# A change to a kernel

A Trainium2 kernel in raw Bass. Each change is traced through the code before it is run; then its result is given, and at the end why.

## The inputs

From the reference program:

~~~python
kernel_name = 'mk_gnn_resnorm_d1_gnn_r8_4009f9'
~~~

The reference program's inputs, by name, type and shape:

~~~text
x: float32 [12500, 128]
src: int32 [200000]
dst: int32 [200000]
L0_gnn_c1_wl: float32 [128, 128]
L0_gnn_c1_bl: float32 [128]
L0_gnn_c1_wr: float32 [128, 128]
L0_gnn_c1_br: float32 [128]
L0_gnn_c1_att: float32 [4, 32]
L0_gnn_c1_bias: float32 [128]
L0_gnn_c2_wl: float32 [128, 128]
L0_gnn_c2_bl: float32 [128]
L0_gnn_c2_wr: float32 [128, 128]
L0_gnn_c2_br: float32 [128]
L0_gnn_c2_att: float32 [4, 32]
L0_gnn_c2_bias: float32 [128]
L0_gnn_f1_w1: float32 [128, 512]
L0_gnn_f1_b1: float32 [512]
L0_gnn_f1_w2: float32 [512, 128]
L0_gnn_f1_b2: float32 [128]
L0_gnn_f2_w1: float32 [128, 512]
L0_gnn_f2_b1: float32 [512]
L0_gnn_f2_w2: float32 [512, 128]
L0_gnn_f2_b2: float32 [128]
L0_gnn_ln1_g: float32 [128]
L0_gnn_ln1_b: float32 [128]
L0_gnn_ln2_g: float32 [128]
L0_gnn_ln2_b: float32 [128]
~~~

## The kernel

This version passes the check below. Parts that the changes do not touch are left out, as marked.

~~~python
from contextlib import ExitStack
import concourse.bass as bass
from concourse import mybir
F32 = mybir.dt.float32
BF16 = mybir.dt.bfloat16
I32 = mybir.dt.int32
I16 = mybir.dt.int16
ALU = mybir.AluOpType
ACT = mybir.ActivationFunctionType
AX_X = mybir.AxisListType.X
DVE = mybir.EngineType.DVE
PE = mybir.EngineType.PE
P = 128
N = 12500
D = 128
H, C = 4, 32
F = 512
E = 200000
TILES = -(-N // P)
NP = TILES * P
CHUNKS = -(-E // P)
# ... lines 22 to 25 left out
Q = 4
NQ = G // Q
W = D + H
RING = 3
BIG = 1.0e30
RESET = -1.0e38
EPS = 1e-5
SLOPE = 0.2
SLOT = G + 1
BT = 7
BATCHES = TILES // BT
FB = F // P
assert STEPS >= CHUNKS + TILES - 1 and GROUPS * G == STEPS and BATCHES * BT == TILES
def wait(eng, sem, value):
    if isinstance(value, int) and value <= 0:
        return
    eng.wait_ge(sem, value)
def hold(eng, sem, value, passed):
    wait(eng, sem, value)
    eng.sem_inc(passed, 1)
def build(nc, a, out):
    top = ExitStack()
    with top:
        def sb(name, shape, dt):
            return top.enter_context(nc.sbuf_tensor(name, shape, dt))
        def sem(name):
            return top.enter_context(nc.semaphore(name))
        xl_table = nc.dram_tensor("xl_table", [NP, D], F32).ap()
# ... lines 54 to 58 left out
        m["sums"] = sb("sums", [P, TILES * W], F32)
# ... lines 60 to 62 left out
        m["ident"] = sb("ident", [P, P], F32)
        m["ident16"] = sb("ident16", [P, P], BF16)
        m["iota_row"] = sb("iota_row", [P, P], BF16)
        m["wproj"] = sb("wproj", [P, 2 * D], F32)
        m["bproj"] = sb("bproj", [P, 2 * D], F32)
# ... lines 68 to 78 left out
        self.work, self.at = work, 0
    def take(self, columns, dt=F32):
        size = {F32: 4, I32: 4, BF16: 2, I16: 2}[dt]
        words = -(-columns * size // 4)
        v = self.work[:, self.at:self.at + words]
        self.at += words
        assert self.at <= self.work.shape[1], self.at
        return v if dt == F32 else v.bitcast(dt)[:, 0:columns]
def prepare(nc, a, m, flag_rows, tile_of_step, tile_offsets):
    ctx = ExitStack()
    with ctx:
        def sem(name):
            return ctx.enter_context(nc.semaphore("p_" + name))
        area = Area(m["work"])
# ... lines 93 to 97 left out
        before = area.take(CHUNKS)
# ... lines 99 to 108 left out
        area2.at = prep2
# ... lines 110 to 120 left out
        turned, moved, rows_out, flags_out, v = sem("turned"), sem("moved"), sem("rows_out"), sem("flags_out"), sem("v")
# ... lines 122 to 124 left out
        def _(sp):
# ... lines 126 to 128 left out
            sp.wait_ge(tiles_out, 16)
            sp.dma_start(tiles_b, tile_of_step.rearrange("k p -> (k p)").partition_broadcast(P)).then_inc(tiles_in, 16)
            sp.wait_ge(rows_out, 1)
            sp.dma_start(tile_offsets.rearrange("a b -> (a b)").partition_broadcast(1), trow[0:1, :]).then_inc(flags_out, 16)
            sp.wait_ge(tables, 1)
            sp.dma_start(flag_rows.rearrange("(k p) f -> p k f", p=P),
                         flags.rearrange("p (k f) -> p k f", k=SB)).then_inc(flags_out, 16)
            sp.wait_ge(flags_out, 32)
        @block.gpsimd
        def _(pool):
# ... lines 139 to 141 left out
            nc.gpsimd.memset(m["ident"][:, :], 0.0).then_inc(ident0, 1)
# ... lines 143 to 146 left out
            for k in range(SB):
                for rows, name in ((src_i, "src_chunks"), (dst_i, "dst_chunks")):
                    nc.gpsimd.indirect_dma_start(
                        out=rows[:, k * P:(k + 1) * P], out_offset=None, in_=a[name],
                        in_offset=bass.IndirectOffsetOnAxis(ap=chunk_idx[:, k:k + 1], axis=0)).then_inc(gathered, 16)
            pool.wait_ge(gathered, 32 * SB)
        @block.vector
        def _(dve):
            n = [0]
            def link(ins):
                n[0] += 1
                ins.then_inc(v, 1)
                dve.wait_ge(v, n[0])
# ... lines 160 to 186 left out
            nc.vector.tensor_scalar(trow[0:1, STEPS + 2:2 * STEPS + 2], tiles_b[0:1, :], float(W), None,
                                    ALU.mult).then_inc(rows_out, 1)
# ... lines 189 to 200 left out
            nc.vector.tensor_scalar(f4[:, :, 0, :], f4[:, :, 0, :], RESET, None, ALU.mult).then_inc(tables, 1)
            nc.vector.tensor_copy(dloc_f[:, 0:1], dloc_f[:, 0:1]).then_inc(turned, 1)
            for k in range(SB):
# ... lines 204 to 206 left out
                nc.vector.tensor_copy(m["dloc"][:, c], ps[k % 2][:, P:2 * P]).then_inc(turned, 1)
        @block.tensor
        def _(pe):
            pe.wait_ge(ident0, 2)
            pe.wait_ge(stair, 1)
            nc.tensor.transpose(ps[0][0:SB, 0:P], tile_of, m["ident"][:, :]).then_inc(tT, 1)
            pe.wait_ge(tC, 1)
            for k in range(SB):
                pe.wait_ge(turned, max(1, k))
                c = slice(k * P, (k + 1) * P)
                nc.tensor.transpose(ps[k % 2][:, 0:P], src_f[:, c], m["ident"][:, :])
                nc.tensor.transpose(ps[k % 2][:, P:2 * P], dloc_f[:, c], m["ident"][:, :]).then_inc(moved, 1)
def load_projection(sp, a, m, layer, sem):
    c = f"c{layer}_"
    sp.dma_start(m["wproj"][:, 0:D], a[c + "wl"]).then_inc(sem, 16)
    sp.dma_start(m["wproj"][:, D:2 * D], a[c + "wr"]).then_inc(sem, 16)
    sp.dma_start(m["bproj"][:, 0:D], a[c + "bl"].partition_broadcast(P)).then_inc(sem, 16)
    sp.dma_start(m["bproj"][:, D:2 * D], a[c + "br"].partition_broadcast(P)).then_inc(sem, 16)
    for h in range(H):
        sp.dma_start(m["att"][h * C:(h + 1) * C, (h + 1) * G - 1:(h + 1) * G],
                     a[c + "att"][h * C:(h + 1) * C, :]).then_inc(sem, 16)
# ... lines 228 to 230 left out
def project_input(nc, a, m, xl_table):
    ctx = ExitStack()
    with ctx:
        def sem(name):
            return ctx.enter_context(nc.semaphore("i_" + name))
        area = Area(m["work"])
        xT = [area.take(BT * P) for _ in range(2)]
        both = [area.take(BT * 2 * D) for _ in range(2)]
        ps = [ctx.enter_context(nc.psum_tensor(f"i_ps{i}", [P, 512], F32)) for i in range(2)]
        w_in, x_in, att0 = sem("w_in"), [sem("x_in0"), sem("x_in1")], sem("att0")
        made, added, hi, mid, rest1, low, stored, both_free = (
            sem(s) for s in ("made", "added", "hi", "mid", "rest1", "low", "stored", "both_free"))
        block = ctx.enter_context(nc.Block())
        x3 = parts_view(m)
        @block.sync
        def _(sp):
            sp.wait_ge(att0, 1)
            load_projection(sp, a, m, 1, w_in)
            with sp.Fori(0, BATCHES // 2) as it:
                for b in range(2):
                    k = it * 2 + b
                    sp.wait_ge(made, k * BT + BT)
                    sp.dma_start(xT[b], a["xT"][:, bass.ds(k * (BT * P), BT * P)]).then_inc(x_in[b], 16)
        @block.gpsimd
        def _(pool):
            nc.gpsimd.memset(m["att"][:, :], 0.0).then_inc(att0, 1)
            with pool.Fori(0, BATCHES // 2) as it:
                for b in range(2):
                    k = it * 2 + b
                    pool.wait_ge(added, k * BT + (BT + 2))
                    pool.dma_start(xl_table[bass.ds(k * (BT * P), BT * P), :].rearrange("(t p) d -> p t d", p=P),
                                   both[b].rearrange("p (t d) -> p t d", t=BT)[:, :, 0:D]).then_inc(stored, 16)
                    pool.wait_ge(stored, k * 16 + 16)
                    pool.sem_inc(both_free, 1)
        @block.tensor
        def _(pe):
            pe.sem_inc(made, 2 * BT)
            pe.wait_ge(w_in, 16 * (4 + H))
            with pe.Fori(0, BATCHES // 2) as it:
                for b in range(2):
                    k = it * 2 + b
                    pe.wait_ge(x_in[b], it * 16 + 16)
                    for j in range(BT):
                        pe.wait_ge(added, k * BT + (j + 1))
                        nc.tensor.matmul(ps[(b * BT + j) % 2][:, 0:2 * D], xT[b][:, j * P:(j + 1) * P],
                                         m["wproj"][:, :], start=True, stop=True).then_inc(made, 1)
        @block.vector
        def _(dve):
            dve.sem_inc(added, 2)
            dve.sem_inc(both_free, 2)
            dve.sem_inc(low, 2)
            with dve.Fori(0, BATCHES // 2) as it:
                for b in range(2):
                    k = it * 2 + b
                    b3 = both[b].rearrange("p (t d) -> p t d", t=BT)
                    for j in range(BT):
                        dve.wait_ge(made, k * BT + (j + 1 + 2 * BT))
                        if j == 0:
                            dve.wait_ge(both_free, k + 1)
                            dve.wait_ge(low, k + 1)
                        nc.vector.tensor_tensor(b3[:, j, :], ps[(b * BT + j) % 2][:, 0:2 * D], m["bproj"][:, :],
                                                ALU.add).then_inc(added, 1)
                    rest = b3[:, :, D:2 * D]
                    tiles = bass.ds(k * BT, BT)
                    dve.wait_ge(hi, k + 1)
                    nc.vector.tensor_tensor(rest, rest, x3[:, tiles, 0, :], ALU.subtract).then_inc(rest1, 1)
                    dve.wait_ge(mid, k + 1)
                    nc.vector.tensor_tensor(x3[:, tiles, 2, :], rest, x3[:, tiles, 1, :], ALU.subtract).then_inc(low, 1)
        @block.scalar
        def _(act):
            with act.Fori(0, BATCHES // 2) as it:
                for b in range(2):
                    k = it * 2 + b
                    rest = both[b].rearrange("p (t d) -> p t d", t=BT)[:, :, D:2 * D]
                    tiles = bass.ds(k * BT, BT)
                    act.wait_ge(added, k * BT + (BT + 2))
                    nc.scalar.copy(x3[:, tiles, 0, :], rest).then_inc(hi, 1)
                    act.wait_ge(rest1, k + 1)
                    nc.scalar.copy(x3[:, tiles, 1, :], rest).then_inc(mid, 1)
def edges(nc, a, m, layer, xl_table, flag_rows, tile_offsets):
    ctx = ExitStack()
    with ctx:
        sems = []
        def sem(name):
            sems.append(nc.alloc_semaphore(f"e{layer}_{name}"))
            return sems[-1]
        def pb(name):
            return ctx.enter_context(nc.psum_tensor(f"e{layer}_{name}", [P, 512], F32))
        area = Area(m["work"])
# ... lines 320 to 338 left out
        rest = area.take(H * G)
# ... lines 340 to 351 left out
        gathered = [[sem(f"gathered{b}_{q}") for q in range(NQ)] for b in range(RING)]
        control = [sem(f"control{b}") for b in range(RING)]
        idx_ready = sem("idx_ready")
        sel_built, selT_turned, selT_made = sem("sel_built"), sem("selT_turned"), sem("selT_made")
        z_summed, z_scaled, z_rect, z_scored = sem("z_summed"), sem("z_scaled"), sem("z_rect"), sem("z_scored")
        scores_kept, last_made, last_turned = sem("scores_kept"), sem("last_made"), sem("last_turned")
        last_split, sel32_made = sem("last_split"), sem("sel32_made")
        found_made, mx_made, mx_picked, chain = sem("found_made"), sem("mx_made"), sem("mx_picked"), sem("chain")
        grow_in, grown, diff_made, weights = sem("grow_in"), sem("grown"), sem("diff_made"), sem("weights")
        messages, summed, folded, zeroed = sem("messages"), sem("summed"), sem("folded"), sem("zeroed")
        passed, scanned, reset_made = sem("passed"), sem("scanned"), sem("reset_made")
        LEAD = 6
        CHAIN = 15
# ... lines 365 to 387 left out
        def _(sp):
            def load(g, r, b):
                wait(sp, folded, g * FOLDS + (1 - 3) * FOLDS)
                for k in range(H + 1):
                    sp.dma_start(flags[b][k * G:(k + 1) * G, :],
                                 flag_rows[bass.ds(g * G, G), :]).then_inc(control[b], 16)
# ... lines 394 to 399 left out
        def _(pool):
            def gather(g, r, b):
                hold(pool, idx_ready, g + 1, passed)
                for s in range(G):
# ... lines 404 to 409 left out
                    ).then_inc(gathered[b][s // Q], 16)
            over_groups(pool, gather, 3, GROUPS)
        @block.tensor
        def _(pe):
            ident = m["ident"]
            ident16 = m["ident16"]
            def turn_sel(g, b, half):
                n = g * 2 + half
                pe.wait_ge(sel_built, g * G + (half + 1) * (G // 2))
                wait(pe, selT_made, n)
# ... lines 420 to 423 left out
            def sum_z(g, r, b, q, tiles):
# ... lines 425 to 427 left out
                wait(pe, z_rect, n - 1)
                for k in range(Q):
                    s = q * Q + k
                    zs = z_ps[q % 2][:, k * P:(k + 1) * P]
                    nc.tensor.matmul(zs, xg[b][:, s, 0:D], ident[:, :], is_transpose=True, start=True, stop=False)
                    for i in range(3):
                        last_i = nc.tensor.matmul(zs, m["xr3"][:, bass.ds(tiles[s % (G // 2)] + i * D, D)], selT[b][:, s, :],
                                                  start=False, stop=(i == 2))
                last_i.then_inc(z_summed, 1)
            def score(g, q):
                n = g * NQ + q
                pe.wait_ge(z_rect, n + 1)
                for k in range(Q):
                    s = q * Q + k
# ... lines 442 to 445 left out
            def weigh(g, b, p):
# ... lines 447 to 449 left out
                wait(pe, folded, g * FOLDS + (2 * p - 3) if p >= 3 else (g - 1) * FOLDS + (G - 3 + 2 * p))
                for s in (2 * p, 2 * p + 1):
                    i = nc.tensor.matmul(o_ps[(b * (G // 2) + p) % 3][:, (s % 2) * W:(s % 2 + 1) * W], sel32[:, s, :],
                                         xg[b][:, s, :], start=True, stop=True)
                i.then_inc(summed, 1)
            def load_tiles(g, r, b, half):
                hold(pe, control[b], r * CONTROL + CONTROL, passed)
                _, tiles = nc.values_load_multi_w_load_instructions(
                    offs[b][0:1, 1 + half * (G // 2):1 + (half + 1) * (G // 2)], engines=(PE,), min_val=0,
                    max_val=(TILES - 1) * 3 * D,
                    skip_runtime_bounds_check_because="the tile is held below TILES")
                return tiles
            def body(g, r, b, new=True, old=True, ahead=True):
                h, c = g - 1, (b + RING - 1) % RING
                g1, r1, b1 = g + 1, r + (b + 1) // RING, (b + 1) % RING
                if old:
                    pe.wait_ge(last_split, h + 1)
                    for s in range(G):
                        cols = slice(s * 3 * (H + 1), (s + 1) * 3 * (H + 1))
                        i = nc.tensor.matmul(seen_ps[:, cols], sel[c][:, s, :], last3[:, cols],
                                             start=True, stop=True)
                    i.then_inc(found_made, 1)
                if new:
                    tiles = load_tiles(g, r, b, 1)
                    sum_z(g, r, b, 2, tiles)
                    score(g, 1)
                if ahead:
                    turn_sel(g1, b1, 0)
                if old:
                    pe.wait_ge(scores_kept, h + 1)
                    hold(pe, mx_made, h + 1, passed)
                    nc.tensor.transpose(scoresT_ps, scores[0:G * H, :], ident[0:G * H, 0:G * H])
                    for s in range(G):
                        i = nc.tensor.matmul(mx_ps[:, s * 3 * H:(s + 1) * 3 * H], selT[c][:, s, :],
                                             mx3[:, s * 3 * H:(s + 1) * 3 * H], start=True, stop=True)
                    i.then_inc(mx_picked, 1)
                if new:
                    sum_z(g, r, b, 3, tiles)
                if ahead:
                    tiles = load_tiles(g1, r1, b1, 0)
                if new:
                    score(g, 2)
# ... lines 492 to 500 stand in the diff
                if new:
                    pe.wait_ge(last_made, g + 1)
                    nc.tensor.transpose(lastT_ps, last[0:G * (H + 1), :], ident[0:G * (H + 1), 0:G * (H + 1)]
                                        ).then_inc(last_turned, 1)
                if ahead:
                    turn_sel(g1, b1, 1)
                    pe.wait_ge(scores_kept, g + 1)
                    score(g1, 0)
            tiles = load_tiles(0, 0, 0, 0)
            turn_sel(0, 0, 0)
            for q in range(2):
                sum_z(0, 0, 0, q, tiles)
            turn_sel(0, 0, 1)
            score(0, 0)
            over_iterations(pe, body)
        @block.scalar
        def _(act):
            def make_idx(g, b):
                nc.scalar.copy(idx[b], m["srcs"][:, bass.ds(g * G, G)]).then_inc(idx_ready, 1)
            def keep_selT(g, b, half):
                act.wait_ge(selT_turned, g * 2 + (half + 1))
                nc.scalar.copy(selT[b][:, half * (G // 2):(half + 1) * (G // 2), :],
                               t_ps[:, :].rearrange("p (s e) -> p s e", e=P)).then_inc(selT_made, 1)
            def scale_z(g, q):
                n = g * NQ + q
                act.wait_ge(z_summed, n + 1)
                wait(act, z_scored, n - 1)
                nc.scalar.activation(z[q % 2], z_ps[q % 2][:, :], ACT.Copy, scale=SLOPE).then_inc(z_scaled, 1)
            def widen_sel(g, b, q):
                wait(act, summed, (g - 1) * (G // 2) + 2 * (q + 1))
                nc.scalar.copy(sel32[:, q * Q:(q + 1) * Q, :], sel[b][:, q * Q:(q + 1) * Q, :]
                               ).then_inc(sel32_made, 1)
            def body(g, r, b, new=True, old=True, ahead=True):
                h, c = g - 1, (b + RING - 1) % RING
                g1, b1 = g + 1, (b + 1) % RING
                if ahead:
                    make_idx(g + 2, (b + 2) % RING)
                if old:
                    widen_sel(h, c, 0)
                    widen_sel(h, c, 1)
                if new:
                    scale_z(g, 2)
                if ahead:
                    keep_selT(g1, b1, 0)
                if old:
                    act.wait_ge(grow_in, h + 1)
                    nc.scalar.activation(grow[:, H:2 * H], grow[:, 0:H], ACT.Exp).then_inc(grown, 1)
                    act.wait_ge(diff_made, h + 1)
                    nc.scalar.activation(xg[c][:, :, D:W], diff.rearrange("p (s h) -> p s h", h=H),
                                         ACT.Exp).then_inc(weights, 1)
                if new:
                    scale_z(g, 3)
                if old:
                    widen_sel(h, c, 2)
                if ahead:
                    scale_z(g1, 0)
                if old:
                    widen_sel(h, c, 3)
                if ahead:
                    scale_z(g1, 1)
                if new:
                    act.wait_ge(last_made, g + 1)
                    nc.scalar.copy(scores[0:G * H, :], score_ps[0:G * H, 0:P]).then_inc(scores_kept, 1)
                if ahead:
                    keep_selT(g1, b1, 1)
# ... lines 566 to 573 left out
        def _(dve):
# ... lines 575 to 583 left out
            def build_sel(g, b, s):
                nc.vector.tensor_scalar(sel[b][:, s, :], m["iota_row"][:, :],
                                        m["dloc"][:, bass.ds(g * G + s, 1)], None, ALU.is_equal).then_inc(sel_built, 1)
# ... lines 587 to 589 left out
            def body(g, r, b, new=True, old=True, ahead=True):
                h, c = g - 1, (b + RING - 1) % RING
                done = [0]
                def mark(ins):
                    done[0] += 1
                    ins.then_inc(chain, 1)
                def settle():
                    dve.wait_ge(chain, h * CHAIN + done[0])
# ... lines 598 to 602 left out
                def link(ins):
                    mark(ins)
                    build(min(1, G - built[0]))
                    settle()
                if old:
# ... lines 608 to 611 left out
                    nc.vector.tensor_tensor(last4[:, 2], lrest3, last4[:, 1], ALU.subtract).then_inc(last_split, 1)
# ... lines 613 to 625 left out
                    nc.vector.tensor_tensor(grow[:, 0:H], found3[:, :, 0], upmax3[:, :, 0],
                                            ALU.subtract).then_inc(grow_in, 1)
# ... lines 628 to 630 left out
                    nc.vector.tensor_tensor(mx4[:, 2], rest3, mx4[:, 1], ALU.subtract).then_inc(mx_made, 1)
# ... lines 632 to 637 left out
                if old:
                    _, tiles = nc.values_load_multi_w_load_instructions(
# ... lines 640 to 650 left out
                    wait(dve, folded, h * FOLDS)
                    carried = m["sums"][:, bass.ds(tiles[0], W)]
# ... lines 653 to 655 left out
                    nc.vector.tensor_tensor(carried[:, D:W], carried[:, D:W], grow[:, H:2 * H],
                                            ALU.mult).then_inc(folded, 1)
                    dve.wait_ge(weights, h + 1)
                def weight_messages(s):
                    x3 = xg[c][:, s, 0:D].rearrange("p (h c) -> p h c", h=H)
                    nc.vector.tensor_tensor(x3, x3, xg[c][:, s, D:W].unsqueeze(2).to_broadcast([P, H, C]),
                                            ALU.mult).then_inc(messages, 1)
                def fold(s):
# ... lines 664 to 666 left out
                    to = m["sums"][:, bass.ds(tiles[s + 1], W)]
                    nc.vector.tensor_tensor(to, to, o_ps[(c * (G // 2) + s // 2) % 3][:, (s % 2) * W:(s % 2 + 1) * W],
                                            ALU.add).then_inc(folded, 1)
# ... lines 670 to 673 left out
                if new:
                    rectify(g, 3)
                for s in range(G):
# ... lines 677 to 680 left out
                    if ahead and s == 10:
                        rectify(g + 1, 0)
                    if new and s == 11:
                        dve.wait_ge(control[b], r * CONTROL + CONTROL)
                        dve.wait_ge(z_scored, g * NQ + NQ)
                        nc.vector.tensor_tensor_scan(running[0:G * H, :], flags[b][0:G * H, 0:P],
                                                     score_ps[0:G * H, 0:P], RESET, ALU.add, ALU.max
                                                     ).then_inc(scanned, 1)
                    if new and s == 13:
                        dve.wait_ge(scanned, g + 1)
                        nc.vector.tensor_tensor(last[0:G * (H + 1), :], running[0:G * (H + 1), :],
                                                flags[b][0:G * (H + 1), P:2 * P], ALU.mult).then_inc(last_made, 1)
                    if new and s == 12:
                        nc.vector.tensor_copy(reset3[:, :, 1:SLOT],
                                              r0[:, bass.ds(g * G, G)].unsqueeze(1).to_broadcast([P, H, G])
                                              ).then_inc(reset_made, 1)
                    if s in (12, 14):
                        build(min(2, G - built[0]))
                if ahead:
                    build(G - built[0])
                    rectify(g + 1, 1)
                assert not old or done[0] == CHAIN, done[0]
            nc.vector.memset(m["sums"][:, :], 0.0).then_inc(zeroed, 1)
            nc.vector.memset(found, -BIG).then_inc(zeroed, 1)
            nc.vector.memset(running, 1.0).then_inc(zeroed, 1)
            nc.vector.memset(reset, RESET).then_inc(zeroed, 1)
            for s in range(G):
                build_sel(0, 0, s)
            dve.wait_ge(zeroed, 4)
            rectify(0, 0)
            rectify(0, 1)
            over_iterations(dve, body)
    nc.clear_and_free_semaphores(sems)
    nc.all_engine_barrier()
def dense(nc, a, m, layer, xl_table, out):
    final = out is not None
    ctx = ExitStack()
    with ctx:
        def sem(name):
            return ctx.enter_context(nc.semaphore(f"d{layer}_{name}"))
# ... lines 721 to 732 stand in the diff
        rows = area.take(4 * D).rearrange("p (k d) -> p k d", k=4)
        den = area.take(BT * H)
        stats = area.take(BT * 6)
# ... lines 736 to 759 stand in the diff
            sp.dma_start(w2, a[f_ + "w2"].rearrange("(f p) d -> p f d", p=P)).then_inc(weights_in, 16)
            sp.dma_start(b1, a[f_ + "b1"]).then_inc(weights_in, 16)
            for k, name in enumerate((f"c{layer}_bias", f_ + "b2", l_ + "g", l_ + "b")):
# ... lines 763 to 921 stand in the diff
    from concourse.bass_utils import run_bass_kernel_spmd
    given = {k.removeprefix("L0_gnn_"): np.asarray(v) for k, v in inputs.items()}
    x = np.zeros((NP, D), np.float32)
    x[:N] = given["x"]
    src = np.zeros(((CHUNKS + 1) * P,), np.int32)
    dst = np.full(((CHUNKS + 1) * P,), NP - 1, np.int32)
    src[:E], dst[:E] = given["src"], given["dst"]
    src, dst = src.reshape(-1, P), dst.reshape(-1, P)
    arrays = {"x": x, "xT": np.ascontiguousarray(x.T), "src_chunks": src, "dst_chunks": dst,
              "last_dst": np.ascontiguousarray(dst[:CHUNKS, P - 1])}
    for k, v in given.items():
        if k in ("x", "src", "dst"):
            continue
        if k.endswith("_att"):
            v = v.reshape(H * C, 1)
        elif k.endswith("_b1"):
            v = np.ascontiguousarray(v.reshape(FB, P).T)
        arrays[k] = v
    nc = bacc.Bacc("TRN2", target_bir_lowering=False, num_devices=1)
    a = {k: nc.dram_tensor("in_" + k, v.shape, mybir.dt.from_np(v.dtype), kind="ExternalInput").ap()
         for k, v in arrays.items()}
    out = nc.dram_tensor("out", [NP, D], F32, kind="ExternalOutput").ap()
    build(nc, a, out)
    r = run_bass_kernel_spmd(nc, [{"in_" + k: v for k, v in arrays.items()}], core_ids=[0])
    return r.results[0]["out"][:N]
~~~

## The check

Each version is built for the chip and then run in the instruction-level simulator with its race detector on. The run must end, and the outputs must be finite and agree with the reference within bounds. A version can fail by a data race, a semaphore race, a deadlock, NaN or inf, wrong values, a read of memory that it has not written, or a refusal by the build. The simulator fills memory that was never written with NaN and refuses most reads of bytes that still belong to an earlier tile. The race detector takes semaphore waits and drains, with what follows from them, as order. Queue order serves between TensorE's matmuls and transposes, except in the row-tile case below; on another engine it does not order a compute instruction's write after an earlier compute instruction's read, whatever the distance. It also counts as data races, when nothing orders them, two engines on one PSUM bank and 32-partition quadrant, reads included; two matmuls from different row tiles of one tiling mode into one bank and quadrant; and two Pool instructions in which different Q7 cores both read or both write the same 16 partitions, the cores being counted from each operand's start partition. A wait on an engine's compute instruction covers its earlier compute instructions. Most reads of SBUF or PSUM bytes last written under another tensor's name are refused, padding included.

## Change 1, to the kernel above

~~~diff
--- before.py
+++ after.py
@@ -492,9 +492,9 @@
                 for p in range(G // 2):
                     if old:
                         weigh(h, c, p)
-                    if ahead and p == 0:
+                    if ahead and p == 2:
                         sum_z(g1, r1, b1, 0, tiles)
-                    if new and p == 2:
+                    if new and p == 3:
                         score(g, 3)
                     if ahead and p == 4:
                         sum_z(g1, r1, b1, 1, tiles)
@@ -721,12 +721,10 @@
         area = Area(m["work"])
         B = BT * P
         h = area.take(B)
+        h_b2 = [area.take(B) for _ in range(2)]
         hT = area.take(B)
-        u = area.take(FB * Q * P).rearrange("p (f n) -> p f n", f=FB)
-        y = area.take(B)
-        yT = area.take(B)
-        xres = area.take(B)
-        both = area.take(BT * 2 * D)
+        u = [area.take(FB * Q * P).rearrange("p (f n) -> p f n", f=FB) for _ in range(2)]
+        y = [area.take(B) for _ in range(2)]
         w1 = area.take(F)
         w2 = area.take(F).rearrange("p (f d) -> p f d", f=FB)
         b1 = area.take(FB)
@@ -736,24 +734,51 @@
         norm = area.take(BT * 2)
         dev = area.take(BT)
         eps = area.take(1)
-        turn_ps = [ctx.enter_context(nc.psum_tensor(f"d{layer}_t{i}", [P, 512], F32)) for i in range(2)]
-        u_ps = [ctx.enter_context(nc.psum_tensor(f"d{layer}_u{i}", [P, 512], F32)) for i in range(FB)]
+        if final:
+            x_beta = [area.take(B) for _ in range(2)]
+        else:
+            yT = area.take(B)
+            both = [area.take(BT * 2 * D) for _ in range(2)]
+        turn_ps = ctx.enter_context(nc.psum_tensor(f"d{layer}_t", [P, 512], F32))
+        u_ps = [ctx.enter_context(nc.psum_tensor(f"d{layer}_u{i}", [P, 512], F32)) for i in range(3)]
         y_ps = [ctx.enter_context(nc.psum_tensor(f"d{layer}_y{i}", [P, 512], F32)) for i in range(2)]
+        p_ps = [ctx.enter_context(nc.psum_tensor(f"d{layer}_p{i}", [P, 512], F32)) for i in range(2)]
         HALVES = ((0, Q), (Q, BT))
-        names = ("weights_in", "x_in", "h_made", "h_turned", "hT_kept", "u_made", "u_kept", "y_made", "y_added",
-                 "chain", "var_made", "dev_made", "normed", "y_turned", "yT_kept", "projected", "added",
-                 "hi", "rest1", "mid", "low", "stored", "att0", "passed", "y_free")
-        (weights_in, x_in, h_made, h_turned, hT_kept, u_made, u_kept, y_made, y_added, chain, var_made, dev_made,
-         normed, y_turned, yT_kept, projected, added, hi, rest1, mid, low, stored, att0, passed, y_free) = (sem(s) for s in names)
-        CHAIN = 3 + 3 + 4 + (3 if final else 0)
+        PAIRS = -(-BT // 2)
+        names = ("weights_in", "h_made", "h_b2_made", "turned", "turn_kept", "u_made", "u_kept", "y_made", "y_added",
+                 "chain", "normed", "var_made", "dev_made", "projected", "added", "hi", "rest1", "mid", "low", "stored", "x_beta_made", "passed", "h_chain")
+        (weights_in, h_made, h_b2_made, turned, turn_kept, u_made, u_kept, y_made, y_added, chain, normed, var_made, dev_made,
+         projected, added, hi, rest1, mid, low, stored, x_beta_made, passed, h_chain) = (sem(s) for s in names)
+        x_in = [sem(f"x_in{b}") for b in range(2)]
+        CHAIN = 7 if final else 4
         NORMS = 2 if final else 1
-        LOADS = 16 * 7
+        H_CHAIN = 3
+        LOADS = 16 * (7 + (0 if final else 4 + H))
         block = ctx.enter_context(nc.Block())
         x3 = parts_view(m)
         sums3 = m["sums"][:, :].rearrange("p (t w) -> p t w", w=W)
         f_, l_ = f"f{layer}_", f"ln{layer}_"
+        def tiles_of(v):
+            return v.rearrange("p (t d) -> p t d", t=BT)
         def rows_of(dram, k):
             return dram[bass.ds(k * B, B), :].rearrange("(t p) d -> p t d", p=P)
+        def h_turn(j, n):
+            if final or isinstance(j, int) and j < 2:
+                return j * 2 + (n + 1)
+            return (j - 1) * 4 + (4 if n else 1)
+        def y_turn(j, n):
+            if isinstance(j, int) and j == BATCHES - 1:
+                return (BATCHES - 1) * 4 + 3 + n
+            return (j + 1) * 4 + (n + (1 if isinstance(j, int) and j == BATCHES - 2 else 2))
+        def over_batches(eng, body):
+            body(0, 0, 0, before=False)
+            body(1, 0, 1)
+            with eng.Fori(0, BATCHES // 2 - 2) as it:
+                for b in range(2):
+                    body(it * 2 + (2 + b), it + 1, b)
+            body(BATCHES - 2, BATCHES // 2 - 1, 0, after2=False)
+            body(BATCHES - 1, BATCHES // 2 - 1, 1, after=False, after2=False)
+            body(BATCHES, BATCHES // 2, 0, new=False, after=False, after2=False)
         @block.sync
         def _(sp):
             sp.dma_start(w1, a[f_ + "w1"]).then_inc(weights_in, 16)
@@ -763,159 +788,235 @@
                 sp.dma_start(rows[:, k, :], a[name].partition_broadcast(P)).then_inc(weights_in, 16)
             if not final:
                 load_projection(sp, a, m, 2, weights_in)
-            else:
-                with sp.Fori(0, BATCHES) as k:
-                    sp.wait_ge(h_made, k + 1)
-                    sp.dma_start(xres.rearrange("p (t d) -> p t d", t=BT), rows_of(a["x"], k)).then_inc(x_in, 16)
+            if final:
+                for k in range(2):
+                    sp.dma_start(tiles_of(x_beta[k]), rows_of(a["x"], k)).then_inc(x_in[k], 16)
+            def body(k, r, b, before=True, new=True, after=True, after2=True):
+                if final and new:
+                    sp.wait_ge(normed, k + 1)
+                    sp.dma_start(rows_of(out, k), tiles_of(y[b])).then_inc(stored, 16)
+                    if after2:
+                        sp.dma_start(tiles_of(x_beta[b]), rows_of(a["x"], k + 2)).then_inc(x_in[b], 16)
+                elif not final and before:
+                    sp.wait_ge(added, k * PAIRS)
+                    sp.dma_start(rows_of(xl_table, k - 1), tiles_of(both[1 - b])[:, :, 0:D]).then_inc(stored, 16)
+            over_batches(sp, body)
+            sp.wait_ge(stored, BATCHES * 16)
         @block.gpsimd
         def _(pool):
-            with pool.Fori(0, BATCHES) as k:
+            def add_b2(k, b):
+                pool.wait_ge(h_made, k + 1)
+                nc.gpsimd.tensor_tensor(tiles_of(h_b2[b]), tiles_of(h), rows[:, 1, :].unsqueeze(1).to_broadcast(
+                    [P, BT, D]), ALU.add).then_inc(h_b2_made, 1)
+            def add_beta(k, r, b):
+                pool.wait_ge(x_in[b], r * 16 + 16)
+                nc.gpsimd.tensor_tensor(tiles_of(x_beta[b]), tiles_of(x_beta[b]), rows[:, 3, :].unsqueeze(1).to_broadcast(
+                    [P, BT, D]), ALU.add).then_inc(x_beta_made, 1)
+            def split(j, b):
+                rest = tiles_of(both[b])[:, :, D:2 * D]
+                tiles = bass.ds(j * BT, BT)
+                hold(pool, added, j * PAIRS + PAIRS, passed)
+                nc.gpsimd.tensor_copy(x3[:, tiles, 0, :], rest).then_inc(hi, 1)
+                hold(pool, hi, j + 1, passed)
+                nc.gpsimd.tensor_tensor(rest, rest, x3[:, tiles, 0, :], ALU.subtract).then_inc(rest1, 1)
+                hold(pool, rest1, j + 1, passed)
+                nc.gpsimd.tensor_copy(x3[:, tiles, 1, :], rest).then_inc(mid, 1)
+                hold(pool, mid, j + 1, passed)
+                nc.gpsimd.tensor_tensor(x3[:, tiles, 2, :], rest, x3[:, tiles, 1, :], ALU.subtract).then_inc(low, 1)
+            def body(k, r, b, before=True, new=True, after=True, after2=True):
+                if before and not final:
+                    split(k - 1, 1 - b)
+                if after2:
+                    add_b2(k + 2, b)
+                    if final:
+                        add_beta(k + 2, r + 1, b)
+            pool.wait_ge(weights_in, LOADS)
+            for k in range(2):
+                add_b2(k, k)
                 if final:
-                    pool.wait_ge(normed, k * NORMS + NORMS)
-                    pool.dma_start(rows_of(out, k), y.rearrange("p (t d) -> p t d", t=BT)).then_inc(stored, 16)
-                else:
-                    pool.wait_ge(added, k * BT + BT)
-                    pool.dma_start(rows_of(xl_table, k),
-                                   both.rearrange("p (t d) -> p t d", t=BT)[:, :, 0:D]).then_inc(stored, 16)
-                pool.wait_ge(stored, k * 16 + 16)
-                pool.sem_inc(y_free, 1)
+                    add_beta(k, 0, k)
+            over_batches(pool, body)
         @block.tensor
         def _(pe):
             ident = m["ident"][:, :]
-            pe.wait_ge(weights_in, LOADS + (0 if final else 16 * (4 + H)))
-            def turn(src, done):
-                for n, (lo, hi_) in enumerate(HALVES):
-                    for j in range(lo, hi_):
-                        i = nc.tensor.transpose(turn_ps[n][:, (j - lo) * P:(j - lo + 1) * P],
-                                                src[:, j * P:(j + 1) * P], ident)
-                    i.then_inc(done, 1)
-            with pe.Fori(0, BATCHES) as k:
-                pe.wait_ge(h_made, k + 1)
-                turn(h, h_turned)
-                for n, (lo, hi_) in enumerate(HALVES):
-                    cols = slice(lo * P, hi_ * P)
-                    pe.wait_ge(hT_kept, k * 2 + (n + 1))
+            pe.wait_ge(weights_in, LOADS)
+            def turn(src, n, count):
+                wait(pe, turn_kept, count - 1)
+                lo, hi_ = HALVES[n]
+                for j in range(lo, hi_):
+                    i = nc.tensor.transpose(turn_ps[:, (j - lo) * P:(j - lo + 1) * P], src[:, j * P:(j + 1) * P], ident)
+                i.then_inc(turned, 1)
+            def first(k, n):
+                lo, hi_ = HALVES[n]
+                pe.wait_ge(turn_kept, h_turn(k, n))
+                for f in range(FB):
+                    i = n * FB + f
+                    before = (k * 2 * FB + (i - 2)) if i >= 3 else (k - 1) * 2 * FB + (6 if i == 2 else 7 + i)
+                    wait(pe, u_kept, before)
+                    nc.tensor.matmul(u_ps[i % 3][:, 0:(hi_ - lo) * P], w1[:, f * P:(f + 1) * P],
+                                     hT[:, lo * P:hi_ * P], start=True, stop=True).then_inc(u_made, 1)
+            def second(k, n):
+                lo, hi_ = HALVES[n]
+                wait(pe, y_added, (k - 1) * 2 + (n + 1))
+                pe.wait_ge(u_kept, k * 2 * FB + (n * FB + FB))
+                for j in range(lo, hi_):
+                    at = slice((j - lo) * P, (j - lo + 1) * P)
                     for f in range(FB):
-                        if n:
-                            pe.wait_ge(u_kept, k * 2 * FB + (f + 1))
-                        nc.tensor.matmul(u_ps[f][:, 0:(hi_ - lo) * P], w1[:, f * P:(f + 1) * P], hT[:, cols],
-                                         start=True, stop=True).then_inc(u_made, 1)
-                    pe.wait_ge(u_kept, k * 2 * FB + (n * FB + FB))
-                    for j in range(lo, hi_):
-                        at = slice((j - lo) * P, (j - lo + 1) * P)
-                        for f in range(FB):
-                            i = nc.tensor.matmul(y_ps[n][:, at], u[:, f, at], w2[:, f, :],
-                                                 start=(f == 0), stop=(f == FB - 1))
-                    i.then_inc(y_made, 1)
-                if not final:
-                    pe.wait_ge(normed, k + 1)
-                    turn(y, y_turned)
-                    pe.wait_ge(yT_kept, k * 2 + 2)
-                    for j in range(BT):
-                        i = nc.tensor.matmul(u_ps[j % FB][:, (j // FB) * 2 * D:(j // FB + 1) * 2 * D],
-                                             yT[:, j * P:(j + 1) * P], m["wproj"][:, :], start=True, stop=True)
-                    i.then_inc(projected, 1)
+                        i = nc.tensor.matmul(y_ps[n][:, at], u[n][:, f, at], w2[:, f, :],
+                                             start=(f == 0), stop=(f == FB - 1))
+                i.then_inc(y_made, 1)
+            def project(j, p):
+                wait(pe, added, j * PAIRS + (p - 1))
+                pe.wait_ge(turn_kept, y_turn(j, 0 if p < 2 else 1))
+                for t in range(2 * p, min(2 * p + 2, BT)):
+                    i = nc.tensor.matmul(p_ps[p % 2][:, (t % 2) * 2 * D:(t % 2 + 1) * 2 * D], yT[:, t * P:(t + 1) * P],
+                                         m["wproj"][:, :], start=True, stop=True)
+                i.then_inc(projected, 1)
+            def body(k, r, b, before=True, new=True, after=True, after2=True):
+                before = before and not final
+                if new:
+                    first(k, 0)
+                if after:
+                    pe.wait_ge(h_made, k + 2)
+                    turn(h, 0, h_turn(k + 1, 0))
+                if new:
+                    second(k, 0)
+                    first(k, 1)
+                if before:
+                    hold(pe, normed, k, passed)
+                    turn(y[1 - b], 0, y_turn(k - 1, 0))
+                if new:
+                    second(k, 1)
+                if before:
+                    turn(y[1 - b], 1, y_turn(k - 1, 1))
+                    project(k - 1, 0)
+                    project(k - 1, 1)
+                if after:
+                    turn(h, 1, h_turn(k + 1, 1))
+                if before:
+                    project(k - 1, 2)
+                    project(k - 1, 3)
+            pe.wait_ge(h_made, 1)
+            turn(h, 0, 1)
+            turn(h, 1, 2)
+            over_batches(pe, body)
         @block.scalar
         def _(act):
-            act.wait_ge(weights_in, LOADS + (0 if final else 16 * (4 + H)))
-            with act.Fori(0, BATCHES) as k:
-                for n, (lo, hi_) in enumerate(HALVES):
-                    act.wait_ge(h_turned, k * 2 + (n + 1))
-                    nc.scalar.copy(hT[:, lo * P:hi_ * P], turn_ps[n][:, 0:(hi_ - lo) * P]).then_inc(hT_kept, 1)
-                for n, (lo, hi_) in enumerate(HALVES):
-                    if n:
-                        act.wait_ge(y_made, k * 2 + 1)
-                    for f in range(FB):
-                        act.wait_ge(u_made, k * 2 * FB + (n * FB + f + 1))
-                        nc.scalar.activation(u[:, f, 0:(hi_ - lo) * P], u_ps[f][:, 0:(hi_ - lo) * P], ACT.Relu,
-                                             bias=b1[:, f:f + 1]).then_inc(u_kept, 1)
-                for r in range(NORMS):
-                    act.wait_ge(var_made, k * NORMS + (r + 1))
-                    nc.scalar.activation(dev, norm[:, 1:2 * BT:2], ACT.Sqrt, bias=eps).then_inc(dev_made, 1)
-                if not final:
-                    for n, (lo, hi_) in enumerate(HALVES):
-                        act.wait_ge(y_turned, k * 2 + (n + 1))
-                        nc.scalar.copy(yT[:, lo * P:hi_ * P], turn_ps[n][:, 0:(hi_ - lo) * P]).then_inc(yT_kept, 1)
-                    rest = both.rearrange("p (t d) -> p t d", t=BT)[:, :, D:2 * D]
-                    tiles = bass.ds(k * BT, BT)
-                    act.wait_ge(added, k * BT + BT)
-                    nc.scalar.copy(x3[:, tiles, 0, :], rest).then_inc(hi, 1)
-                    act.wait_ge(rest1, k + 1)
-                    nc.scalar.copy(x3[:, tiles, 1, :], rest).then_inc(mid, 1)
+            act.wait_ge(weights_in, LOADS)
+            def keep(to, n, count):
+                lo, hi_ = HALVES[n]
+                act.wait_ge(turned, count)
+                nc.scalar.copy(to[:, lo * P:hi_ * P], turn_ps[:, 0:(hi_ - lo) * P]).then_inc(turn_kept, 1)
+            def relu(k, n):
+                lo, hi_ = HALVES[n]
+                for f in range(FB):
+                    i = n * FB + f
+                    act.wait_ge(u_made, k * 2 * FB + (i + 1))
+                    nc.scalar.activation(u[n][:, f, 0:(hi_ - lo) * P], u_ps[i % 3][:, 0:(hi_ - lo) * P], ACT.Relu,
+                                         bias=b1[:, f:f + 1]).then_inc(u_kept, 1)
+            def deviate(j, r):
+                act.wait_ge(var_made, j * NORMS + (r + 1))
+                nc.scalar.activation(dev, norm[:, 1:2 * BT:2], ACT.Sqrt, bias=eps).then_inc(dev_made, 1)
+            def body(k, r, b, before=True, new=True, after=True, after2=True):
+                if new:
+                    relu(k, 0)
+                if after:
+                    keep(hT, 0, h_turn(k + 1, 0))
+                if before:
+                    deviate(k - 1, 0)
+                if new:
+                    relu(k, 1)
+                if before and final:
+                    deviate(k - 1, 1)
+                if before and not final:
+                    keep(yT, 0, y_turn(k - 1, 0))
+                    keep(yT, 1, y_turn(k - 1, 1))
+                if after:
+                    keep(hT, 1, h_turn(k + 1, 1))
+            keep(hT, 0, 1)
+            keep(hT, 1, 2)
+            over_batches(act, body)
         @block.vector
         def _(dve):
-            nc.vector.memset(eps, EPS).then_inc(att0, 1)
-            dve.sem_inc(y_free, 1)
-            dve.wait_ge(att0, 1)
-            dve.wait_ge(weights_in, LOADS + (0 if final else 16 * (4 + H)))
-            h3 = h.rearrange("p (t d) -> p t d", t=BT)
-            y3 = y.rearrange("p (t d) -> p t d", t=BT)
+            nc.vector.memset(eps, EPS)
+            dve.wait_ge(weights_in, LOADS)
             norm3 = norm.rearrange("p (t k) -> p t k", k=2)
+            den3 = den.rearrange("p (t h) -> p t h", h=H)
             def all_tiles(k):
                 return rows[:, k, :].unsqueeze(1).to_broadcast([P, BT, D])
-            with dve.Fori(0, BATCHES) as k:
+            def make_h(k):
                 done = [0]
+                def link(ins):
+                    done[0] += 1
+                    ins.then_inc(h_chain, 1)
+                    dve.wait_ge(h_chain, k * H_CHAIN + done[0])
+                sums = sums3[:, bass.ds(k * BT, BT), :]
+                link(nc.vector.tensor_scalar(den3, sums[:, :, D:W], 1e-16, None, ALU.add))
+                link(nc.vector.reciprocal(den, den))
+                wait(dve, h_b2_made, k)
+                wait(dve, turned, h_turn(k - 1, 1))
+                link(nc.vector.tensor_tensor(
+                    h.rearrange("p (t h c) -> p t h c", t=BT, h=H),
+                    sums[:, :, 0:D].rearrange("p t (h c) -> p t h c", h=H),
+                    den3.unsqueeze(3).to_broadcast([P, BT, H, C]), ALU.mult))
+                nc.vector.tensor_tensor(tiles_of(h), tiles_of(h), all_tiles(0), ALU.add).then_inc(h_made, 1)
+            def body(k, _, b, before=True, new=True, after=True, after2=True):
+                done = [0]
+                yb, y3 = y[b], tiles_of(y[b])
                 def link(ins):
                     done[0] += 1
                     ins.then_inc(chain, 1)
                     dve.wait_ge(chain, k * CHAIN + done[0])
-                def normalize(r, affine):
+                def standardize(r):
                     for j in range(BT):
                         i = nc.vector.bn_stats(stats[:, j * 6:(j + 1) * 6], y3[:, j, :])
                     link(i)
                     dve.sem_inc(passed, 1)
-                    for j in range(BT - 1):
-                        nc.vector.bn_aggr(norm3[:, j, :], stats[:, j * 6:(j + 1) * 6])
-                    nc.vector.bn_aggr(norm3[:, BT - 1, :], stats[:, (BT - 1) * 6:BT * 6]).then_inc(var_made, 1)
+                    for j in range(BT):
+                        i = nc.vector.bn_aggr(norm3[:, j, :], stats[:, j * 6:(j + 1) * 6])
+                    i.then_inc(var_made, 1)
                     dve.wait_ge(var_made, k * NORMS + (r + 1))
                     dve.wait_ge(dev_made, k * NORMS + (r + 1))
                     link(nc.vector.reciprocal(dev, dev))
                     for j in range(BT):
-                        ins = nc.vector.tensor_scalar(y3[:, j, :], y3[:, j, :], norm3[:, j, 0:1], dev[:, j:j + 1],
-                                                      ALU.subtract, ALU.mult)
-                    if not affine:
-                        ins.then_inc(normed, 1)
+                        i = nc.vector.tensor_scalar(y3[:, j, :], y3[:, j, :], norm3[:, j, 0:1], dev[:, j:j + 1],
+                                                    ALU.subtract, ALU.mult)
+                    return i
+                if new:
+                    if final:
+                        wait(dve, stored, (k - 1) * 16)
+                    dve.wait_ge(h_b2_made, k + 1)
+                    for n, (lo, hi_) in enumerate(HALVES):
+                        dve.wait_ge(y_made, k * 2 + (n + 1))
+                        nc.vector.tensor_tensor(yb[:, lo * P:hi_ * P], y_ps[n][:, 0:(hi_ - lo) * P],
+                                                h_b2[b][:, lo * P:hi_ * P], ALU.add).then_inc(y_added, 1)
+                if before and not final:
+                    j = k - 1
+                    wait(dve, stored, (j - 1) * 16)
+                    wait(dve, low, j - 1)
+                    for p in range(PAIRS):
+                        dve.wait_ge(projected, j * PAIRS + (p + 1))
+                        t = min(2, BT - 2 * p)
+                        nc.vector.tensor_tensor(
+                            tiles_of(both[1 - b])[:, 2 * p:2 * p + t, :],
+                            p_ps[p % 2][:, 0:t * 2 * D].rearrange("p (t d) -> p t d", t=t),
+                            m["bproj"][:, :].unsqueeze(1).to_broadcast([P, t, 2 * D]), ALU.add).then_inc(added, 1)
+                if new:
+                    dve.wait_ge(y_added, k * 2 + 2)
+                    link(standardize(0))
+                    link(nc.vector.tensor_tensor(y3, y3, all_tiles(2), ALU.mult))
+                    if final:
+                        dve.wait_ge(x_beta_made, k + 1)
+                        link(nc.vector.tensor_tensor(yb, yb, x_beta[b], ALU.add))
+                        standardize(1).then_inc(normed, 1)
                     else:
-                        link(ins)
-                        link(nc.vector.tensor_tensor(y3, y3, all_tiles(2), ALU.mult))
                         nc.vector.tensor_tensor(y3, y3, all_tiles(3), ALU.add).then_inc(normed, 1)
-                sums = sums3[:, bass.ds(k * BT, BT), :]
-                den3 = den.rearrange("p (t h) -> p t h", h=H)
-                link(nc.vector.tensor_scalar(den3, sums[:, :, D:W], 1e-16, None, ALU.add))
-                link(nc.vector.reciprocal(den, den))
-                link(nc.vector.tensor_tensor(
-                    h.rearrange("p (t h c) -> p t h c", t=BT, h=H),
-                    sums[:, :, 0:D].rearrange("p t (h c) -> p t h c", h=H),
-                    den3.unsqueeze(3).to_broadcast([P, BT, H, C]), ALU.mult))
-                nc.vector.tensor_tensor(h3, h3, all_tiles(0), ALU.add).then_inc(h_made, 1)
-                if final:
-                    dve.wait_ge(y_free, k + 1)
-                for n, (lo, hi_) in enumerate(HALVES):
-                    dve.wait_ge(y_made, k * 2 + (n + 1))
-                    link(nc.vector.tensor_tensor(y[:, lo * P:hi_ * P], y_ps[n][:, 0:(hi_ - lo) * P],
-                                                 h[:, lo * P:hi_ * P], ALU.add))
-                link(nc.vector.tensor_tensor(y3, y3, all_tiles(1), ALU.add))
-                normalize(0, True)
-                if final:
-                    dve.wait_ge(normed, k * NORMS + 1)
-                    dve.wait_ge(x_in, k * 16 + 16)
-                    link(nc.vector.tensor_tensor(y, y, xres, ALU.add))
-                    normalize(1, False)
-                else:
-                    dve.wait_ge(projected, k + 1)
-                    b3 = both.rearrange("p (t d) -> p t d", t=BT)
-                    for j in range(BT):
-                        nc.vector.tensor_tensor(b3[:, j, :], u_ps[j % FB][:, (j // FB) * 2 * D:(j // FB + 1) * 2 * D],
-                                                m["bproj"][:, :], ALU.add).then_inc(added, 1)
-                    rest = b3[:, :, D:2 * D]
-                    tiles = bass.ds(k * BT, BT)
-                    dve.wait_ge(hi, k + 1)
-                    nc.vector.tensor_tensor(rest, rest, x3[:, tiles, 0, :], ALU.subtract).then_inc(rest1, 1)
-                    dve.wait_ge(mid, k + 1)
-                    nc.vector.tensor_tensor(x3[:, tiles, 2, :], rest, x3[:, tiles, 1, :], ALU.subtract).then_inc(low, 1)
-                    dve.wait_ge(low, k + 1)
-                    dve.wait_ge(stored, k * 16 + 16)
-                assert done[0] == CHAIN, (done[0], CHAIN)
+                    if after2:
+                        make_h(k + 2)
+                    assert done[0] == CHAIN, done[0]
+            make_h(0)
+            make_h(1)
+            over_batches(dve, body)
 def kernel(**inputs):
     import numpy as np
     import concourse.bacc as bacc
~~~

### Trace

1. Diff inventory, in order.
   - `edges`, PE body: `sum_z(g1, r1, b1, 0, tiles)` moves from p == 0 to p == 2 and `score(g, 3)` from p == 2 to p == 3. Touches `z_ps`, `z_rect`, `z_summed`, `z_scored`.
   - `dense` buffers: `h_b2`, `u` and `y` become pairs. `xres` becomes the pair `x_beta`, and `both` becomes a pair.
   - PSUM: one `turn_ps`, three `u_ps`, two `y_ps`, two `p_ps`.
   - Semaphores: `turned`/`turn_kept` serve all transposes; `h_b2_made`, `x_beta_made`, `h_chain` and paired `x_in` are new. Helpers are `tiles_of`, `h_turn`, `y_turn`, `over_batches`.
   - Sync now issues the stores; Pool does the b2 add, beta add and split.
   - PE, ACT and DVE become software-pipelined bodies; `make_h(k + 2)` stands in DVE's body k.

2. Edges. TILES = 98, and `W` = 132. Question: can the later `sum_z(g1, 0)` starve anyone? It waits for `z_rect` n-1 = 4g+3, meaning `rectify(g, 2)`, whose bank `z_ps[0]` it reuses. Of the folds, weigh p = 1 and 2 wait only on those of the previous group, since `2 * p - 3` applies from p = 3. ACT's `scale_z(g1, 0)` follows `widen_sel(h, c, 2)`, which waits on the previous group's `summed`. `scale_z(g1, 1)` needs `z_scored` 4g+4, from `score(g, 3)` at p = 3, before `sum_z(g1, 1)` at p = 4. No cycle in the printed lines. The fold schedule at s = 10 and 11 is left out, so nothing rests on it.

3. Space. PSUM is 1+3+2+2 = 8 tensors of 2 KiB, and the Trainium skill's PSUM page gives 8 banks: exact fit. The size of `work` is left out, so the SBUF total cannot be formed.

4. Turn counts for layer 1 (not final). The prologue gives 1, 2. Body 0 turns h(1): 3, 4. Body 1: h(2) half 0 = 5, y(0) = 6, 7, h(2) half 1 = 8. `h_turn(2, 0)` = 4+1 = 5, `h_turn(2, 1)` = 8 and `y_turn(0, 0)` = 6 agree. Middle: body 6 gives h(7) = 25, y(5) = 26, 27, h(7) = 28; `h_turn(7, 0)` = 6*4+1 = 25. Last: body 12 gives 49, 50, 51, 52; body 13 gives y(12) = 53, 54; body 14 gives 55, 56. `y_turn(13, 0)` = 52+3 = 55. The numbers hold.

5. `u_ps[i % 3]`. For i = 3 the wait is `u_kept` 8k+1, the reader of i = 0. For i = 0 it is 8(k-1)+7 (reader i = 6), for i = 1 it is 8(k-1)+8 (i = 7), for i = 2 it is 8(k-1)+6 (i = 5). Every bank waits for its last reader. `p_ps`: p = 0 waits `added` 4j-1, the reader of p = 2 of j-1; closed likewise.

6. DVE prologue. `make_h(0)`: `h_turn(-1, 1)` = 0, so the wait is skipped. `make_h(1)` waits for `h_b2_made` 1 and `turned` 2. Pool's `add_b2(0, 0)` waits `h_made` 1, and PE's two first turns wait `h_made` 1. Both arrive, and `h_made` reaches 2. `eps` is memset without an increment, but ACT's first reader waits for `var_made`, a later DVE instruction, which covers it.

7. Body 0 on each engine, layer 1.
   - PE: `first(0, 0)`, then `pe.wait_ge(h_made, k + 2)` = 2, met; turn 3; `second(0, 0)`, `first(0, 1)`, `second(0, 1)`, turn 4.
   - ACT: `relu(0, 0)`, `keep(hT, 0, 3)`, no deviate because `before=False`, `relu(0, 1)`, `keep(hT, 1, 4)`.
   - DVE: y adds after `y_made` 1 and 2, then `standardize(0)`. It runs `bn_stats`, then `bn_aggr` with `var_made` = 1, then `dve.wait_ge(dev_made, k * NORMS + (r + 1))` = 1.

   Question: who brings `dev_made` to 1? Only `deviate`, and for j = 0 it is called as `deviate(k - 1, 0)` in ACT's body 1.

8. ACT's body 1, in order: `relu(1, 0)`; `keep(hT, 0, h_turn(2, 0))`, which waits for `turned` 5; then `deviate(0, 0)`. `relu(1, 0)` can run: PE `first(1, 0)` needs `turn_kept` 3 and the earlier `u_kept`. The fifth turn is PE's body 1: `pe.wait_ge(h_made, k + 2)` = 3, then `turn(h, 0, 5)`.

9. Where is `h_made` = 3? The only increment is the last instruction of `make_h`, called for 0, 1 and then as `make_h(k + 2)`. `make_h(2)` stands at the end of DVE's body 0, below `link(standardize(0))`, both multiplies and adds, and `normed`. So DVE waits `dev_made` 1 inside `standardize(0)` before it can reach `make_h(2)`.

10. The ring is closed:
   - DVE body 0 waits for `dev_made` 1.
   - ACT gives it only after `keep(hT, 0, 5)`, which waits for `turned` 5.
   - PE gives that only after `h_made` 3.
   - DVE gives that only after `dev_made` 1.

   Possible escape: an initial `sem_inc` on one of the four. The new dense text has none on `dev_made`, `turned` or `h_made`; its sole DVE `sem_inc` is on `passed`. Another escape would be ACT running `deviate` ahead of `keep`. The skill's TensorE page has ACT strict FIFO, so the blocked keep holds it. PE's reorder pulls only weight loads ahead. In `final` the order is the same: `h_turn(2, 0)` is again 5, with `h_made` 3 needed.

11. Remaining places, briefly. `stored` is waited for at (k-1)*16 while store k-1 may be in flight on the same semaphore. The skill's DMA page warns that a later DMA's increments can fill such a count. In final mode the wait guards the rewrite of `y[b]`, and in layer 1 `both[1 - b]`. That is a possible semaphore race, but its first positive threshold is at body 2 in final and at body 3 in layer 1, beyond the point where DVE stops. The Pool split holds each step on its own previous semaphore, and all its operands are in SBUF, legal for Pool.

12. Weighing: the four-link cycle needs no particular timing and arises in the first batch of the first `dense` call. The `stored` suspicion lies behind it. The expected outcome is that the run stops with DVE, ACT and PE waiting on each other.

Verdict before the run: it deadlocks (chance of passing: 4 in 100).

### Result

The version deadlocked.

~~~text
DeadlockException: Deadlock detected!
simulate(): machine quiescent with 28 timeline(s) still parked — deadlock:
  core 0 I-8441: parked on SemWait { wait: SyncWait { sync_type: semaphore, id: 141, ant_name: Some("d1_added"), wait_mode: sem_ge_imm, wait_value: Some(4), wait_reg: None }, receive_overhead_ns: 0 }
  core 0 I-8492: parked on SemWait { wait: SyncWait { sync_type: semaphore, id: 128, ant_name: Some("d1_h_made"), wait_mode: sem_ge_imm, wait_value: Some(3), wait_reg: None }, receive_overhead_ns: 35 }
  core 0 I-8715: parked on SemWait { wait: SyncWait { sync_type: semaphore, id: 128, ant_name: Some("d1_h_made"), wait_mode: sem_ge_imm, wait_value: Some(3), wait_reg: None }, receive_overhead_ns: 12 }
  core 0 I-9288: parked on SemWait { wait: SyncWait { sync_type: semaphore, id: 130, ant_name: Some("d1_turned"), wait_mode: sem_ge_imm, wait_value: Some(5), wait_reg: None }, receive_overhead_ns: 8 }
[cut]
~~~

## Trying a fix

Step 10 found it: `d1_h_made` 3 and `d1_turned` 5 are its PE and ACT links; `d1_added` 4 is downstream, and the message is cut. `make_h(k + 2)` must precede DVE's `dev_made` waits, final's second included. For step 11's `stored` race each buffer gets its own semaphore.

~~~diff
--- before.py
+++ after.py
@@ -747,7 +747,8 @@
         PAIRS = -(-BT // 2)
         names = ("weights_in", "h_made", "h_b2_made", "turned", "turn_kept", "u_made", "u_kept", "y_made", "y_added",
-                 "chain", "normed", "var_made", "dev_made", "projected", "added", "hi", "rest1", "mid", "low", "stored", "x_beta_made", "passed", "h_chain")
+                 "chain", "normed", "var_made", "dev_made", "projected", "added", "hi", "rest1", "mid", "low", "x_beta_made", "passed", "h_chain")
         (weights_in, h_made, h_b2_made, turned, turn_kept, u_made, u_kept, y_made, y_added, chain, normed, var_made, dev_made,
-         projected, added, hi, rest1, mid, low, stored, x_beta_made, passed, h_chain) = (sem(s) for s in names)
+         projected, added, hi, rest1, mid, low, x_beta_made, passed, h_chain) = (sem(s) for s in names)
+        stored = [sem(f"stored{b}") for b in range(2)]
         x_in = [sem(f"x_in{b}") for b in range(2)]
         CHAIN = 7 if final else 4
@@ -795,12 +796,13 @@
                 if final and new:
                     sp.wait_ge(normed, k + 1)
-                    sp.dma_start(rows_of(out, k), tiles_of(y[b])).then_inc(stored, 16)
+                    sp.dma_start(rows_of(out, k), tiles_of(y[b])).then_inc(stored[b], 16)
                     if after2:
                         sp.dma_start(tiles_of(x_beta[b]), rows_of(a["x"], k + 2)).then_inc(x_in[b], 16)
                 elif not final and before:
                     sp.wait_ge(added, k * PAIRS)
-                    sp.dma_start(rows_of(xl_table, k - 1), tiles_of(both[1 - b])[:, :, 0:D]).then_inc(stored, 16)
+                    sp.dma_start(rows_of(xl_table, k - 1), tiles_of(both[1 - b])[:, :, 0:D]).then_inc(stored[1 - b], 16)
             over_batches(sp, body)
-            sp.wait_ge(stored, BATCHES * 16)
+            for b in range(2):
+                sp.wait_ge(stored[b], BATCHES // 2 * 16)
         @block.gpsimd
         def _(pool):
@@ -961,5 +963,5 @@
                     den3.unsqueeze(3).to_broadcast([P, BT, H, C]), ALU.mult))
                 nc.vector.tensor_tensor(tiles_of(h), tiles_of(h), all_tiles(0), ALU.add).then_inc(h_made, 1)
-            def body(k, _, b, before=True, new=True, after=True, after2=True):
+            def body(k, r, b, before=True, new=True, after=True, after2=True):
                 done = [0]
                 yb, y3 = y[b], tiles_of(y[b])
@@ -985,5 +987,5 @@
                 if new:
                     if final:
-                        wait(dve, stored, (k - 1) * 16)
+                        wait(dve, stored[b], r * 16)
                     dve.wait_ge(h_b2_made, k + 1)
                     for n, (lo, hi_) in enumerate(HALVES):
@@ -993,5 +995,5 @@
                 if before and not final:
                     j = k - 1
-                    wait(dve, stored, (j - 1) * 16)
+                    wait(dve, stored[1 - b], (r - 1 + b) * 16)
                     wait(dve, low, j - 1)
                     for p in range(PAIRS):
@@ -1003,4 +1005,6 @@
                             m["bproj"][:, :].unsqueeze(1).to_broadcast([P, t, 2 * D]), ALU.add).then_inc(added, 1)
                 if new:
+                    if after2:
+                        make_h(k + 2)
                     dve.wait_ge(y_added, k * 2 + 2)
                     link(standardize(0))
@@ -1012,6 +1016,4 @@
                     else:
                         nc.vector.tensor_tensor(y3, y3, all_tiles(3), ALU.add).then_inc(normed, 1)
-                    if after2:
-                        make_h(k + 2)
                     assert done[0] == CHAIN, done[0]
             make_h(0)
~~~

DVE now brings `h_made` to k + 3 before either deviation wait, so PE and ACT reach both `deviate` calls. The `y` additions still precede `h_made`, guarding `h_b2[b]`; `turned` and `h_b2_made` guard `h`. Each store semaphore receives seven completions, and no later store on it is in flight at a reuse wait. One semaphore is added. The main risk is a hidden race or wrong value beyond the first batch, especially in final mode, which has not run. Chance of passing: 80 in 100.

The patched version passed the check.

The run confirms that the patched version ends with values in bounds and no race reported, in both modes; it was not run on a chip. Moving `make_h(k + 2)` cures the deadlock and keeps the pipeline. `standardize(0)` now stands behind `make_h`'s waits for `turned` and `h_b2_made`. The paired `stored` closes a race by the counting rule, but no run tested those hunks alone, so none shows whether the check asks for them.

## Why change 1 failed

The deciding rule comes from the code: no increment may stand behind a wait that needs it. Before the change each batch's `h_made` and `deviate` fell in one body and waited on nothing of a later batch. A chip would hang too: semaphore waits block there as well, and the Trainium skill's debugging page names an unsatisfiable set of waits as a cause of hangs. Not run on a chip.

The trace in hindsight. The forecast was right, by the real cause. Steps 7 to 10 decided it, step 9 by placing `make_h(2)` behind `standardize(0)`. The printed part of the message shows the waits for `h_made` 3 and `turned` 5. One of its two lines on `d1_h_made` is Pool's `add_b2(2, 0)`, which waits downstream of the ring. DVE's wait for `dev_made` 1 is not in the printed part; it follows from the code.

Step 1 lists `h_b2` among buffers that become pairs; it is a new pair.

Steps 10 and 12 miscount: "an initial `sem_inc` on one of the four" and "The four-link cycle". The ring has three waits on three semaphores, `dev_made`, `turned` and `h_made`.

Step 2 rested partly on left-out `score`, `weigh` and fold lines. Step 3 left the SBUF total open. The patched version's pass settles both: the space sufficed, and `edges` ran to its end.

Step 11's doubt about the single `stored` is sound by the counting rule. Store k-1 in final mode, or j-1 in layer 1, is ordered neither after the wait nor after the completions that it counts. The deadlock came first, and the patched version had already split the semaphore, so no run shows the check reporting it.

To carry over. When a change software-pipelines a loop over several engines, write down for each engine's prologue, first bodies, a steady body and the last ones which increment for a later batch stands behind a wait for an earlier batch's result, and follow those waits across the engines until they end or close.
